# A change to a kernel

A Trainium2 kernel in raw Bass. Each change is traced through the code before it is run; then its result is given, and at the end why.

## The inputs

From the reference program:

~~~python
kernel_name = 'mk_flamingo_gated_d1_seqx_r8_5c1ed3'
~~~

The reference program's inputs, by name, type and shape:

~~~text
x: float32 [32, 128, 128]
ctx_1024: float32 [32, 128, 128]
mask_BxSxS2_bk1: bool [32, 128, 128]
g_xattn: float32 [1]
g_ffn: float32 [1]
L0_xattn_Wq: float32 [128, 128]
L0_xattn_bq: float32 [128]
L0_xattn_Wk: float32 [128, 128]
L0_xattn_bk: float32 [128]
L0_xattn_Wv: float32 [128, 128]
L0_xattn_bv: float32 [128]
L0_xattn_Wo: float32 [128, 128]
L0_xattn_bo: float32 [128]
L0_ffn_Wg: float32 [128, 8]
L0_ffn_bg: float32 [8]
L0_ffn_Wt: float32 [128, 1]
L0_ffn_bt: float32 [1]
L0_ffn_W1: float32 [8, 128, 512]
L0_ffn_b1: float32 [8, 512]
L0_ffn_W2: float32 [8, 512, 128]
L0_ffn_b2: float32 [8, 128]
~~~

## The kernel

This version passes the check below. Parts that the changes do not touch are left out, as marked.

~~~python
from contextlib import ExitStack
import concourse.bass as bass
from concourse import mybir
F32 = mybir.dt.float32
F32R = mybir.dt.float32r
BF16 = mybir.dt.bfloat16
U8 = mybir.dt.uint8
I32 = mybir.dt.int32
ALU = mybir.AluOpType
ACT = mybir.ActivationFunctionType
AX = mybir.AxisListType
P = 128
B, S, D = 32, 128, 128
H, HD = 16, 8
E, FF = 8, 512
TOK = B * S
GB = 2
GT = GB * S
NG = B // GB
SLABS, ROWS = 4, 4
# ... lines 21 to 27 left out
HBUF = 8
NGATE = E + 1
EPS = 1e-5
SCALE = float(HD) ** -0.5
# ... lines 32 to 43 stand in the diff
    n_nxt = len(order) - n_prv - n_cur
    at = present.index(what) + 1
    if cur is None and prv is None:
        return at
    if cur is None:
        return n_nxt * NG + n_cur * NG + n_prv * (NG - 1) + at
    if nxt is None:
        return n_nxt * NG + n_cur * (NG - 1) + n_prv * (NG - 2) + at
# ... lines 52 to 59 stand in the diff
    phase_b = ExitStack()
    with ctx:
        def sb(name, shape, dt, stack=ctx):
            return stack.enter_context(nc.sbuf_tensor(name, shape, dt))
        def sem(name):
            return ctx.enter_context(nc.semaphore(name))
        x_all = sb("x_all", [P, B, D], F32)
        x2_high = sb("x2_high", [P, TOK], F32R)
        x2_low = sb("x2_low", [P, TOK], F32R)
# ... lines 69 to 72 left out
        ident = sb("ident_sb", [P, P], F32)
        ident_b = sb("ident_b", [P, P], BF16)
        gates = sb("gates", [P, 2], F32)
        tanh_g = sb("tanh_g", [P, 2], F32)
        def sa(name, shape, dt):
            return sb(name, shape, dt, phase_a)
        k_masked = sa("k_masked", [P, SLABS, ROWS, GT], F32R)
        q_masked = sa("q_masked", [P, SLABS, ROWS, GT], F32R)
        k_stack = sa("k_stack", [P, SLABS, GT], F32R)
        q_stack = sa("q_stack", [P, SLABS, GT], F32R)
        k_cur = sa("k_cur", [P, SLABS, GT], F32R)
        probs = sa("probs", [P, 2, 8 * S], F32)
        v_pad = sa("v_pad", [P, GB, H, 32], F32)
        ctx_sb = sa("ctx_sb", [P, GB, D], F32)
        xn = sa("xn", [P, GB, D], F32)
        xT_high = sa("xT_high", [P, GT], F32R)
# ... lines 89 to 95 stand in the diff
        masked_ident = sa("masked_ident", [P, P], BF16)
        wqk_raw = probs[:, 0, 0:2 * SLABS * P]
        wv_raw = probs[:, 1, 0:P]
        wqk_high = sa("wqk_high", [P, 2 * SLABS * P], F32R)
        wqk_low = sa("wqk_low", [P, 2 * SLABS * P], F32R)
        wv_high = sa("wv_high", [P, P], F32R)
        wv_low = sa("wv_low", [P, P], F32R)
        wo_sb = sa("wo_sb", [P, P], F32)
        bqk = sa("bqk", [P, 2 * SLABS], F32)
        bqk_low = sa("bqk_low", [P, 2 * SLABS], F32)
        low_rows = sa("low_rows_sb", [P, 2 * SLABS], F32)
        bv_row = sa("bv_row", [P, P], F32)
        bo_row = sa("bo_row", [P, P], F32)
        bg_row = sa("bg_row", [P, NGATE], F32)
        wg_sb = sa("wg_sb", [P, NGATE], F32)
# ... lines 111 to 115 left out
        neg_max = sa("neg_max", [P, GB, H], F32)
        max_parts = sa("max_parts", [P, GB, 2 * H], F32R)
        maxT = sa("maxT", [2 * H, GT], F32R)
        headsT = sa("headsT", [P, GB, 2 * P], F32)
        sums_r = sa("sums_r", [P, GB * H], F32)
        merged = sa("merged", [P, GB * H, HD], F32)
        mergedT = sa("mergedT", [P, GT], F32)
        x_biased = sa("x_biased", [P, GB, D], F32)
# ... lines 124 to 126 left out
        x2n = sa("x2n", [P, GB, D], F32)
        x2T = sa("x2T_sb", [P, GT], F32)
        w_raw = sa("w_raw", [P, 512], F32)
        logits = sa("logits", [P, B, NGATE], F32)
# ... lines 131 to 144 left out
        w_row = sbb("w_row", [P, 2, BT], F32)
        weighted = sbb("weighted", [P, 2, BT], F32)
        yT = sbb("yT", [P, BT], F32)
        y_out = sbb("y_out", [P, TPB, D], F32)
# ... lines 149 to 156 stand in the diff
        ps_w = psum_b.enter_context(nc.psum_tensor("ps_w", [P, BT], F32))
        ps_t = psum_b.enter_context(nc.psum_tensor("ps_t", [P, TPB, D], F32))
        ps_y = psum_b.enter_context(nc.psum_tensor("ps_y", [P, 2, BT], F32))
        psum_b.close()
        psum_g = ExitStack()
        ps_wT = psum_g.enter_context(nc.psum_tensor("ps_wT", [P, 4, 1024], BF16))
        psum_g.close()
        x_in = sem("x_in")
        x_rest_in = sem("x_rest_in")
        waited = sem("waited")
        wts_in = sem("wts_in")
        ctx_in = sem("ctx_in")
# ... lines 169 to 171 left out
        const_pool = sem("const_pool")
# ... lines 173 to 178 left out
        ln1_done = sem("ln1_done")
        pad_done = sem("pad_done")
        xn_scaled = sem("xn_scaled")
# ... lines 182 to 189 stand in the diff
        pv_done = [sem("pv0_done"), sem("pv1_done")]
        headsT_done = sem("headsT_done")
        km_in = sem("km_in")
        kcur_in = sem("kcur_in")
        qm_in = sem("qm_in")
        max_in = sem("max_in")
        maxhigh_done = sem("maxhigh_done")
        max_done = sem("max_done")
        recip_done = sem("recip_done")
        merged_done = sem("merged_done")
        biased_done = sem("biased_done")
# ... lines 201 to 205 left out
        x2n_done = sem("x2n_done")
        x2T_done = sem("x2T_done")
        x2high_done = sem("x2high_done")
        x2low_done = sem("x2low_done")
# ... lines 210 to 231 left out
        block = ctx.enter_context(nc.Block())
        N_WTS = 14 * 16
        def settle(eng):
# ... lines 235 to 247 stand in the diff
            if not (isinstance(n, int) and n <= 0):
                eng.wait_ge(s, n)
        def fill_T(cur, b):
            return cur * (2 * GB) + (GB + b + 1)
        def fill_N(cur, b):
            return b + 1 if cur is None else cur * (2 * GB) + (2 * GB + b + 1)
        def natural_over(group):
            return group * (2 * GB) + GB
        def loop(eng, body):
# ... lines 257 to 273 left out
        def _(sp):
# ... lines 275 to 287 left out
            sp.dma_start(bo_row[:], a["bo"].partition_broadcast(P)).then_inc(wts_in, 16)
            sp.dma_start(wo_sb[:], a["woT"]).then_inc(wts_in, 16)
            sp.dma_start(wg_sb[:], a["wg"]).then_inc(wts_in, 16)
            sp.dma_start(bg_row[:], a["bg"].partition_broadcast(P)).then_inc(wts_in, 16)
# ... lines 292 to 294 left out
            sp.dma_start(x_all[:, GB:, :], a["x"][GB * S:, :].rearrange("(b p) d -> p b d", p=P)).then_inc(x_rest_in, 16)
            def body(prv, cur, nxt):
                it = (prv, cur, nxt)
# ... lines 298 to 309 stand in the diff
                        settle(sp)
                    else:
                        sp.wait_ge(pad_done, 2)
# ... lines 313 to 321 stand in the diff
                        settle(sp)
                    sp.dma_start(k_cur[:].bitcast(F32), k_stack[:].bitcast(F32)).then_inc(kcur_in, 16)
                    for r in range(ROWS):
                        rows = slice(32 * r, 32 * r + 24)
                        sp.dma_start(q_masked[rows, :, r, :].bitcast(F32), q_stack[rows, :, :].bitcast(F32)).then_inc(qm_in, 16)
                    dyn = prv is not None and not isinstance(prv, int)
                    ahead = cur + 2 if dyn else nxt + 1
                    at = bass.ds(ahead, 1) if dyn else ahead
                    misc_wait_full(sp, "ctxT", it)
                    settle(sp)
                    sp.dma_start(ctx_sb[:], ctx_v[at]).then_inc(ctx_in, 16)
# ... lines 333 to 346 left out
        def _(pool):
# ... lines 348 to 353 left out
            for n, (lo, hi) in enumerate(((0, GB), (GB, B))):
                pool.wait_ge(ln1_aggr, hi)
                nc.gpsimd.tensor_scalar(rstd[:, lo:hi], mean_var[:, lo:hi, 1], EPS, 1.0, ALU.add, ALU.mult).then_inc(ln1_pool, 1)
# ... lines 357 to 359 left out
                nc.gpsimd.tensor_tensor(shift[:, lo:hi], mean_var[:, lo:hi, 0], rstd[:, lo:hi], ALU.mult).then_inc(ln1_pool, 1)
                pool.wait_ge(ln1_pool, 4 * n + 3)
                nc.gpsimd.tensor_scalar(shift[:, lo:hi], shift[:, lo:hi], -1.0, 0.0, ALU.mult, ALU.add).then_inc(ln1_pool, 1)
                pool.wait_ge(ln1_pool, 4 * n + 4)
                if n == 0:
                    for b in range(GB):
                        nc.gpsimd.tensor_scalar(xn[:, b, :], x_all[:, b, :], rstd[:, b:b + 1], shift[:, b:b + 1],
                                                ALU.mult, ALU.add).then_inc(xn_done, 1)
                    pool.wait_ge(wts_in, N_WTS)
# ... lines 369 to 380 stand in the diff
                                                ALU.mult).then_inc(xn_scaled, 1)
                        pool.wait_ge(xn_scaled, cur + 1)
# ... lines 383 to 388 stand in the diff
                    nc.gpsimd.tensor_tensor(rstd2[:], rstd2[:], power[:, 0:GB], ALU.pow).then_inc(rstd2_done, 1)
                if nxt is not None:
                    if cur is not None:
                        pool.wait_ge(scores_full[1], natural_over(cur))
                        settle(pool)
# ... lines 394 to 403 stand in the diff
                    pool.wait_ge(wsplit_high, nxt + 1)
                    settle(pool)
                    nc.gpsimd.tensor_tensor(w_low[:, bass.ds(nxt, 1), :], w_raw[:],
                                            w_high[:, bass.ds(nxt, 1), :].bitcast(F32), ALU.subtract).then_inc(wsplit_done, 1)
                    if cur is not None:
# ... lines 409 to 414 stand in the diff
            pool.wait_ge(x2high_done, NG)
            nc.gpsimd.memset(expert_wT[:], 0.0).then_inc(wT_zeroed, 1)
            nc.gpsimd.dma_start(sel_words[:], a["sel"]).then_inc(sel_in, 16)
            pool.wait_ge(sel_in, 16)
            nc.gpsimd.tensor_copy(sel[:].rearrange("p e m -> p (e m)"), sel_words[:].bitcast(U8)).then_inc(sel_done, 1)
            def body_b(g):
                for e in range(1, E):
# ... lines 422 to 424 left out
                    nc.gpsimd.tensor_tensor(yT[:], yT[:], weighted[:, e % 2, :], ALU.add).then_inc(added, 1)
            loop_b(pool, body_b)
        @block.scalar
        def _(act):
            act.wait_ge(wts_in, N_WTS)
            nc.scalar.activation(tanh_g[:], gates[:], ACT.Tanh).then_inc(qk_w_done, 1)
            nc.scalar.activation(wqk_high[:, SLABS * P:], wqk_raw[:, SLABS * P:], ACT.Copy).then_inc(qk_w_done, 1)
            nc.scalar.activation(wqk_high[:, 0:SLABS * P], wqk_raw[:, 0:SLABS * P], ACT.Copy).then_inc(qk_w_done, 1)
            nc.scalar.activation(wv_high[:], wv_raw, ACT.Copy).then_inc(qk_w_done, 1)
            nc.scalar.activation(ident_b[:], ident[:], ACT.Copy).then_inc(const_act, 1)
            nc.scalar.activation(masked_ident[:], ident[:], ACT.Copy, scale=MASKED).then_inc(const_act, 1)
            def exp_half(cur, b, u):
                act.wait_ge(scores_full[u], fill_T(cur, b))
                wait_count(act, pv_done[u], cur * GB + b)
                nc.scalar.activation(probs[:, u, :], scores[:, 2 * u:2 * u + 2, :].rearrange("p a c -> p (a c)"),
# ... lines 440 to 476 stand in the diff
            nc.scalar.activation(g_thr[:], logits[:, :, E], ACT.Exp, scale=-1.0).then_inc(g_act, 1)
            act.wait_ge(wT_zeroed, 1)
            for q in range(4):
                act.wait_ge(g_full, q + 1)
                nc.scalar.activation(expert_wT[0:3 * E, 1024 * q:1024 * (q + 1)], ps_wT[0:3 * E, q, :], ACT.Copy).then_inc(g_copied, 1)
            wait_spare_loads(act)
            def body_b(g):
                for j in range(CH):
# ... lines 485 to 487 left out
                    nc.scalar.activation(h_sb[:, j % HBUF, :], ps_h[:, j % 4, :], ACT.Gelu_apprx_tanh,
                                         bias=b1_sb[:, j:j + 1]).then_inc(h_done, 1)
# ... lines 490 to 495 left out
        def _(dve):
            def ln1(lo, hi):
                for t in range(lo, hi):
                    nc.vector.bn_stats(stats[:, t, :], x_all[:, t, :]).then_inc(ln1_stats, 1)
                for t in range(lo, hi):
                    dve.wait_ge(ln1_stats, t + 1)
                    nc.vector.bn_aggr(mean_var[:, t, :], stats[:, t, :]).then_inc(ln1_aggr, 1)
            nc.vector.memset(q_masked[:].bitcast(F32), 0.0).then_inc(pad_done, 1)
            nc.vector.memset(k_masked[:].bitcast(F32), 0.0).then_inc(pad_done, 1)
            dve.wait_ge(x_in, 16)
            ln1(0, GB)
            dve.wait_ge(wts_in, N_WTS)
            nc.vector.tensor_tensor(bqk_low[:], bqk[:], low_rows[:], ALU.mult).then_inc(bias_low_done, 1)
            dve.wait_ge(qk_w_done, 4)
            nc.vector.tensor_tensor(wqk_low[:], wqk_raw, wqk_high[:].bitcast(F32), ALU.subtract).then_inc(qk_w_done, 1)
            nc.vector.tensor_tensor(wv_low[:], wv_raw, wv_high[:].bitcast(F32), ALU.subtract).then_inc(qk_w_done, 1)
            def max_half(cur, b, u):
                dve.wait_ge(scores_full[u], fill_N(cur, b))
                nc.vector.tensor_reduce(neg_max[:, b, 8 * u:8 * u + 8],
                                        scores[:, 2 * u:2 * u + 2, :].rearrange("p a (r k) -> p (a r) k", k=S),
# ... lines 516 to 549 stand in the diff
                        settle(dve)
                        t = bass.ds(prv * GB + b, 1)
# ... lines 552 to 599 stand in the diff
                    settle(dve)
                    nc.vector.bn_aggr(mean_var2[:, b, :], stats2[:, b, :]).then_inc(aggr2_done, 1)
                dve.wait_ge(aggr2_done, prv * GB + GB)
                nc.vector.tensor_scalar(rstd2[:], mean_var2[:, :, 1], EPS, None, ALU.add).then_inc(var2_done, 1)
            loop(dve, body)
            steps = [0]
            def step(ins):
                steps[0] += 1
                ins.then_inc(g_dve, 1)
                dve.wait_ge(g_dve, steps[0])
            wide = [P, B, E]
# ... lines 611 to 649 left out
            def body_b(g):
                def high(j):
                    dve.wait_ge(h_done, g * CH + (j + 1))
                    wait_count(dve, w2_done, g * CH + (j - HBUF + 1))
                    V.tensor_copy(h_high[:, j % HBUF, :], h_sb[:, j % HBUF, :]).then_inc(high2_done, 1)
# ... lines 655 to 659 left out
                for j in range(CH):
                    if j + 1 < CH:
                        high(j + 1)
                    low(j)
                    if j == 2 and not (isinstance(g, int) and g == 0):
# ... lines 665 to 670 left out
            finish(NB - 1)
        @block.tensor
        def _(pe):
# ... lines 674 to 773 stand in the diff
                    dst = scores[:, s, :].rearrange("p (r q) -> p r q", r=ROWS)
                    mm(dst, k_cur[:, s, b * S:(b + 1) * S], q_masked[:, s, :, b * S:(b + 1) * S], start=True, stop=False)
                    ins = mm(dst, mask_cur[:, b, :], masked_ident[:].unsqueeze(1).to_broadcast([P, ROWS, P]),
                             start=False, stop=True)
# ... lines 778 to 807 stand in the diff
            pe.wait_ge(g_dve, 20)
            for q in range(4):
                for k in range(8):
                    ins = nc.tensor.transpose(ps_wT[0:3 * E, q, k * P:(k + 1) * P], w_parts[:, 8 * q + k, :], ident_b[:])
                ins.then_inc(g_full, 1)
# ... lines 813 to 815 left out
            pe.wait_ge(x2low_done, NG)
            pe.wait_ge(x2high_done, NG)
            def second(g, j):
# ... lines 819 to 823 left out
                dst = ps_y[:, e % 2, :]
                cols = slice(f * P, (f + 1) * P)
# ... lines 826 to 828 left out
            def untranspose(g):
                pe.wait_ge(added, (g + 1) * (E - 1))
                wait_count(pe, t_read, g)
                for t in range(TPB):
                    ins = nc.tensor.transpose(ps_t[:, t, :], yT[:, t * P:(t + 1) * P], ident[:])
                ins.then_inc(t_full, 1)
            def body_b(g):
                for j in range(CH):
# ... lines 837 to 839 left out
                    cols = slice(f * P, (f + 1) * P)
# ... lines 841 to 855 left out
def kernel(**inputs):
# ... lines 857 to 860 left out
    def stack(w, axis_last):
        w = w.reshape(SLABS, ROWS, HD, axis_last)
        out = np.zeros((SLABS, ROWS, COMBOS, HD, axis_last), w.dtype)
        for c in range(3):
            out[:, :, c] = w
# ... lines 866 to 872 stand in the diff
    sel = np.zeros((P, E, P), np.uint8)
    for e in range(E):
        for j in range(3):
            sel[E * j + e, e, :] = 1
    w2 = v["L0_ffn_W2"].reshape(E, FC, P, D).transpose(0, 2, 1, 3).reshape(E, P, FC * D)
    arrays = {
        "x": v["x"].reshape(TOK, D),
        "ctx": v["ctx_1024"].reshape(TOK, D),
        "mask": v["mask_BxSxS2_bk1"].view(np.int32),
        "wqk": np.concatenate([stack(v["L0_xattn_Wq"], D).T, stack(v["L0_xattn_Wk"], D).T], 1),
        "bqk": np.concatenate([bk.reshape(SLABS, P), bq.reshape(SLABS, P)], 0).T,
        "low_rows": low.reshape(2 * SLABS, P).T,
# ... lines 885 to 909 left out
~~~

## The check

Each version is built for the chip and then run in the instruction-level simulator with its race detector on. The run must end, and the outputs must be finite and agree with the reference within bounds. A version can fail by a data race, a semaphore race, a deadlock, NaN or inf, wrong values, a read of memory that it has not written, or a refusal by the build. The simulator fills memory that was never written with NaN and refuses most reads of bytes that still belong to an earlier tile.

## Change 1, to the kernel above

~~~diff
--- before.py
+++ after.py
@@ -32,12 +32,16 @@
 MASKED = -(2.0 ** 126)
 MAX_THRESHOLD = 0.125
 NW = 2 * E
-BANK0 = ["xT", "p0", "p2", "p3", "p5", "p7", "heads"]
-BANK1 = ["ctxT", "p1", "max", "p4", "p6", "v", "merged", "wo", "x2T", "gate"]
+BANKS = [["max", "p23", "x2T", "gate", "merged"],
+         ["ctxT", "p01", "p67", "heads"],
+         ["xT", "p45", "v", "wo"]]
 OF_CUR = {"max", "heads", "merged", "wo"}
 OF_PRV = {"x2T", "gate"}
-def fills(order, what, it):
+def bank_of(what):
+    return [what in order for order in BANKS].index(True)
+def fills(what, it):
     prv, cur, nxt = it
+    order = BANKS[bank_of(what)]
     present = [w for w in order if (prv if w in OF_PRV else cur if w in OF_CUR else nxt) is not None]
     n_prv = sum(w in OF_PRV for w in order)
     n_cur = sum(w in OF_CUR for w in order)
@@ -52,8 +56,6 @@
     if prv is None:
         return n_nxt + at
     return cur * len(order) + (n_nxt - n_prv + at)
-def bank_of(what):
-    return 0 if what in BANK0 else 1
 def gated_block(nc, a):
     ctx = ExitStack()
     phase_a = ExitStack()
@@ -89,7 +91,7 @@
         xT_low = sa("xT_low", [P, GT], F32R)
         ctxT_high = sa("ctxT_high", [P, GT], F32R)
         ctxT_low = sa("ctxT_low", [P, GT], F32R)
-        part = sa("part", [P, 2, GT], F32R)
+        part = sa("part", [P, 4, GT], F32R)
         mask_words = sa("mask_words", [P, GB, S // 4], I32)
         mask_nxt = sa("mask_nxt", [P, GB, S], BF16)
         mask_cur = sa("mask_cur", [P, GB, S], BF16)
@@ -149,8 +151,8 @@
         phase_b.close()
         psum_a = ExitStack()
         scores = psum_a.enter_context(nc.psum_tensor("scores", [P, 4, 512], F32))
-        misc = psum_a.enter_context(nc.psum_tensor("misc", [P, 2, 512], F32))
-        heads = psum_a.enter_context(nc.psum_tensor("heads", [P, GB, 512], F32))
+        misc = psum_a.enter_context(nc.psum_tensor("misc", [P, 3, 512], F32))
+        heads = psum_a.enter_context(nc.psum_tensor("heads", [P, GB, 256], F32))
         psum_a.close()
         psum_b = ExitStack()
         ps_h = psum_b.enter_context(nc.psum_tensor("ps_h", [P, 4, BT], F32))
@@ -182,8 +184,8 @@
         xn_done = sem("xn_done")
         high_done = sem("high_done")
         part_done = sem("part_done")
-        misc_full = [sem("misc0_full"), sem("misc1_full")]
-        misc_read = [sem("misc0_read"), sem("misc1_read")]
+        misc_full = [sem("misc0_full"), sem("misc1_full"), sem("misc2_full")]
+        misc_read = [sem("misc0_read"), sem("misc1_read"), sem("misc2_read")]
         scores_full = [sem("scores0_full"), sem("scores1_full")]
         scores_read = [sem("scores0_read"), sem("scores1_read")]
         probs_done = [sem("probs0_done"), sem("probs1_done")]
@@ -235,13 +237,13 @@
             eng.sem_inc(waited, 1)
         def misc_wait_full(eng, what, it):
             k = bank_of(what)
-            eng.wait_ge(misc_full[k], fills([BANK0, BANK1][k], what, it))
+            eng.wait_ge(misc_full[k], fills(what, it))
         def misc_wait_read(eng, what, it):
             k = bank_of(what)
-            eng.wait_ge(misc_read[k], fills([BANK0, BANK1][k], what, it))
+            eng.wait_ge(misc_read[k], fills(what, it))
         def misc_wait_free(eng, what, it):
             k = bank_of(what)
-            n = fills([BANK0, BANK1][k], what, it)
+            n = fills(what, it)
             if not (isinstance(n, int) and n == 1):
                 eng.wait_ge(misc_read[k], n - 1)
         def wait_count(eng, s, n):
@@ -298,12 +300,13 @@
                 if cur is not None:
                     misc_wait_read(sp, "max", it)
                     settle(sp)
-                    for r in range(ROWS):
-                        for j in range(2):
-                            sp.dma_start(q_masked[32 * r + 24 + j:32 * r + 25 + j, :, r, :].bitcast(F32),
-                                         maxT[H * j + SLABS * r:H * j + SLABS * r + SLABS, :].bitcast(F32)).then_inc(max_in, 16)
-                if nxt is not None:
-                    misc_wait_read(sp, "p3", it)
+                    for j in range(2):
+                        sp.dma_start(q_masked[24 + j:25 + j, :, :, :].rearrange("p s r q -> p (s r) q").bitcast(F32),
+                                     maxT[H * j:H * j + H, :].bitcast(F32)).then_inc(max_in, 16)
+                if nxt is not None:
+                    misc_wait_read(sp, "p01", it)
+                    settle(sp)
+                    misc_wait_read(sp, "p23", it)
                     settle(sp)
                     if cur is not None:
                         sp.wait_ge(scores_full[1], natural_over(cur))
@@ -313,9 +316,9 @@
                     for r in range(ROWS):
                         rows = slice(32 * r, 32 * r + 32)
                         sp.dma_start(k_masked[rows, :, r, :].bitcast(F32), k_stack[rows, :, :].bitcast(F32)).then_inc(km_in, 16)
-                    misc_wait_read(sp, "p6", it)
+                    misc_wait_read(sp, "p45", it)
                     settle(sp)
-                    misc_wait_read(sp, "p7", it)
+                    misc_wait_read(sp, "p67", it)
                     settle(sp)
                     if cur is not None:
                         sp.wait_ge(scores_full[1], fill_T(cur, GB - 1))
@@ -369,12 +372,11 @@
                     pool.wait_ge(qk_w_done, 1)
                     nc.gpsimd.tensor_scalar(bo_row[:], bo_row[:], tanh_g[:, 0:1], 0.0, ALU.mult, ALU.add).then_inc(const_pool, 1)
             def body(prv, cur, nxt):
-                it = (prv, cur, nxt)
                 if nxt is not None:
                     if cur is not None:
                         last = {None: (None, None, 0), 0: (None, 0, 1)}.get(prv if prv is None or isinstance(prv, int) else "x")
-                        n = fills(BANK0, "xT", last) if last else (cur - 1) * len(BANK0) + fills(BANK0, "xT", (0, 0, 0))
-                        pool.wait_ge(misc_full[0], n)
+                        k = bank_of("xT")
+                        pool.wait_ge(misc_full[k], fills("xT", last) if last else (cur - 1) * len(BANKS[k]) + fills("xT", (0, 0, 0)))
                         settle(pool)
                         ts = bass.ds(cur * GB + GB, GB)
                         nc.gpsimd.tensor_tensor(xn[:], x_all[:, ts, :], rstd[:, ts].unsqueeze(2).to_broadcast([P, GB, D]),
@@ -383,6 +385,9 @@
                         settle(pool)
                         nc.gpsimd.tensor_tensor(xn[:], xn[:], shift[:, ts].unsqueeze(2).to_broadcast([P, GB, D]),
                                                 ALU.add).then_inc(xn_done, GB)
+                if cur is not None:
+                    nc.gpsimd.tensor_tensor(x_biased[:], x_all[:, bass.ds(cur * GB, GB), :],
+                                            bo_row[:].unsqueeze(1).to_broadcast([P, GB, D]), ALU.add).then_inc(biased_done, 1)
                 if prv is not None:
                     pool.wait_ge(var2_done, prv + 1)
                     settle(pool)
@@ -394,10 +399,6 @@
                     pool.wait_ge(mask_in, 16 * nxt + 16)
                     settle(pool)
                     nc.gpsimd.tensor_copy(mask_nxt[:], mask_words[:].bitcast(U8)).then_inc(masknxt_done, 1)
-                if cur is not None:
-                    nc.gpsimd.tensor_tensor(x_biased[:], x_all[:, bass.ds(cur * GB, GB), :],
-                                            bo_row[:].unsqueeze(1).to_broadcast([P, GB, D]), ALU.add).then_inc(biased_done, 1)
-                if nxt is not None:
                     pool.wait_ge(w_in, 16 * nxt + 16)
                     settle(pool)
                     nc.gpsimd.tensor_copy(w_high[:, bass.ds(nxt, 1), :], w_raw[:]).then_inc(wsplit_high, 1)
@@ -409,6 +410,11 @@
                         pool.wait_ge(scores_full[1], fill_T(cur, GB - 1))
                         settle(pool)
                     nc.gpsimd.tensor_copy(mask_cur[:], mask_words[:].bitcast(U8)).then_inc(maskcur_done, 1)
+                if prv is not None:
+                    pool.wait_ge(x2high_done, prv + 1)
+                    settle(pool)
+                    nc.gpsimd.tensor_tensor(x2_low[:, bass.ds(prv * GT, GT)], x2T[:],
+                                            x2_high[:, bass.ds(prv * GT, GT)].bitcast(F32), ALU.subtract).then_inc(x2low_done, 1)
             pool.wait_ge(const_pool, 5)
             loop(pool, body)
             wait_spare_loads(pool)
@@ -440,37 +446,53 @@
                                      ACT.Exp, scale=SCALE).then_inc(scores_read[u], 1)
             def body(prv, cur, nxt):
                 it = (prv, cur, nxt)
-                if nxt is not None:
-                    misc_wait_full(act, "xT", it)
-                    nc.scalar.activation(xT_high[:], misc[:, 0, 0:GT], ACT.Copy).then_inc(high_done, 1)
-                    misc_wait_full(act, "ctxT", it)
-                    nc.scalar.activation(ctxT_high[:], misc[:, 1, 0:GT], ACT.Copy).then_inc(high_done, 1)
+                def high(dst, what):
+                    misc_wait_full(act, what, it)
+                    nc.scalar.activation(dst[:], misc[:, bank_of(what), 0:GT], ACT.Copy).then_inc(high_done, 1)
+                def parts(i):
+                    what = f"p{i}{i + 1}"
+                    misc_wait_full(act, what, it)
+                    if i >= SLABS:
+                        misc_wait_read(act, f"p{i - 4}{i - 3}", it)
+                    for k in range(2):
+                        nc.scalar.activation(part[:, (i + k) % 4, :], misc[:, bank_of(what), k * GT:(k + 1) * GT], ACT.Identity,
+                                             scale=low_rows[:, i + k:i + k + 1],
+                                             bias=bqk_low[:, i + k:i + k + 1]).then_inc(part_done, 1)
+                if nxt is not None:
+                    high(ctxT_high, "ctxT")
+                if cur is not None:
+                    misc_wait_full(act, "max", it)
+                    wait_count(act, max_in, cur * 32)
+                    nc.scalar.activation(maxT[:], misc[0:2 * H, bank_of("max"), 0:GT], ACT.Copy).then_inc(misc_read[0], 1)
+                if nxt is not None:
+                    high(xT_high, "xT")
                     if cur is None:
                         act.wait_ge(bias_low_done, 1)
-                for i in range(2 * SLABS):
-                    if i == SLABS - 1 and cur is not None:
-                        misc_wait_full(act, "max", it)
-                        wait_count(act, max_in, cur * (2 * ROWS * 16))
-                        nc.scalar.activation(maxT[:], misc[0:2 * H, 1, 0:GT], ACT.Copy).then_inc(misc_read[1], 1)
-                    if nxt is not None:
-                        misc_wait_full(act, f"p{i}", it)
-                        nc.scalar.activation(part[:, i % 2, :], misc[:, bank_of(f"p{i}"), 0:GT], ACT.Identity,
-                                             scale=low_rows[:, i:i + 1], bias=bqk_low[:, i:i + 1]).then_inc(part_done, 1)
-                if cur is not None:
-                    for b in range(GB):
-                        for u in range(2):
-                            exp_half(cur, b, u)
-                    for b in range(GB):
-                        act.wait_ge(pv_done[1], cur * GB + (b + 1))
-                        nc.scalar.activation(headsT[:, b, :], heads[:, b, 0:2 * P], ACT.Copy).then_inc(headsT_done, 1)
-                    misc_wait_full(act, "merged", it)
-                    nc.scalar.activation(mergedT[:], misc[:, 1, 0:GT], ACT.Copy).then_inc(misc_read[1], 1)
+                    parts(0)
+                    parts(2)
+                if cur is not None:
+                    exp_half(cur, 0, 0)
+                if nxt is not None:
+                    parts(4)
+                if cur is not None:
+                    exp_half(cur, 0, 1)
+                if nxt is not None:
+                    parts(6)
+                if cur is not None:
+                    exp_half(cur, 1, 0)
+                    exp_half(cur, 1, 1)
                 if prv is not None:
                     misc_wait_full(act, "x2T", it)
                     wait_count(act, x2low_done, prv)
-                    nc.scalar.activation(x2T[:], misc[:, 1, 0:GT], ACT.Copy).then_inc(misc_read[1], 1)
+                    nc.scalar.activation(x2T[:], misc[:, bank_of("x2T"), 0:GT], ACT.Copy).then_inc(misc_read[0], 1)
+                if prv is not None:
                     misc_wait_read(act, "x2T", it)
                     nc.scalar.activation(x2_high[:, bass.ds(prv * GT, GT)], x2T[:], ACT.Copy).then_inc(x2high_done, 1)
+                if cur is not None:
+                    act.wait_ge(pv_done[1], cur * GB + GB)
+                    nc.scalar.activation(headsT[:], heads[:], ACT.Copy).then_inc(headsT_done, 1)
+                    misc_wait_full(act, "merged", it)
+                    nc.scalar.activation(mergedT[:], misc[:, bank_of("merged"), 0:GT], ACT.Copy).then_inc(misc_read[0], 1)
             loop(act, body)
             act.wait_ge(g_dve, 2)
             nc.scalar.activation(g_exp[:], g_exp[:], ACT.Exp).then_inc(g_act, 1)
@@ -516,34 +538,31 @@
                                         AX.X, ALU.max, negate=True).then_inc(scores_read[u], 1)
             def body(prv, cur, nxt):
                 it = (prv, cur, nxt)
-                if nxt is not None:
-                    misc_wait_full(dve, "xT", it)
+                def stacks(i):
+                    k = bank_of(f"p{i}{i + 1}")
+                    dve.wait_ge(part_done, nxt * (2 * SLABS) + (i + 2))
+                    for j in (i, i + 1):
+                        dst = (k_stack if j < SLABS else q_stack)[:, j % SLABS, :]
+                        ins = nc.vector.scalar_tensor_tensor(dst, misc[:, k, (j - i) * GT:(j - i + 1) * GT], bqk[:, j:j + 1],
+                                                             part[:, j % 4, :].bitcast(F32), ALU.add, ALU.subtract)
+                    ins.then_inc(misc_read[k], 1)
+                if nxt is not None:
+                    misc_wait_full(dve, "ctxT", it)
                     dve.wait_ge(high_done, 2 * nxt + 1)
-                    nc.vector.tensor_tensor(xT_low[:], misc[:, 0, 0:GT], xT_high[:].bitcast(F32), ALU.subtract).then_inc(misc_read[0], 1)
+                    nc.vector.tensor_tensor(ctxT_low[:], misc[:, bank_of("ctxT"), 0:GT], ctxT_high[:].bitcast(F32), ALU.subtract).then_inc(misc_read[1], 1)
                     dve.wait_ge(high_done, 2 * nxt + 2)
-                    nc.vector.tensor_tensor(ctxT_low[:], misc[:, 1, 0:GT], ctxT_high[:].bitcast(F32), ALU.subtract).then_inc(misc_read[1], 1)
+                    nc.vector.tensor_tensor(xT_low[:], misc[:, bank_of("xT"), 0:GT], xT_high[:].bitcast(F32), ALU.subtract).then_inc(misc_read[2], 1)
                 if prv is not None:
                     for b in range(GB):
                         nc.vector.bn_stats(stats2[:, b, :], x_all[:, bass.ds(prv * GB + b, 1), :].rearrange("p b d -> p (b d)")).then_inc(stats2_done, 1)
+                    second_norm_var(prv)
                 if nxt is not None:
                     wait_count(dve, km_in, nxt * (ROWS * 16))
                     wait_count(dve, kcur_in, nxt * 16)
                     wait_count(dve, qm_in, nxt * (ROWS * 16))
-                    for i in range(2 * SLABS):
-                        dve.wait_ge(part_done, nxt * (2 * SLABS) + (i + 1))
-                        dst = (k_stack if i < SLABS else q_stack)[:, i % SLABS, :]
-                        k = bank_of(f"p{i}")
-                        nc.vector.scalar_tensor_tensor(dst, misc[:, k, 0:GT], bqk[:, i:i + 1],
-                                                       part[:, i % 2, :].bitcast(F32), ALU.add, ALU.subtract).then_inc(misc_read[k], 1)
-                        if i == SLABS - 1 and prv is not None:
-                            second_norm_var(prv)
-                elif prv is not None:
-                    second_norm_var(prv)
-                if nxt is not None:
-                    if cur is None:
-                        dve.wait_ge(x_rest_in, 16)
-                        ln1(GB, B)
-                        dve.wait_ge(const_pool, 4)
+                    stacks(0)
+                    stacks(2)
+                    stacks(4)
                 if prv is not None:
                     for b in range(GB):
                         dve.wait_ge(rstd2_done, prv + 1)
@@ -552,48 +571,49 @@
                         nc.vector.tensor_scalar(x2n[:, b, :], x_all[:, t, :].rearrange("p b d -> p (b d)"),
                                                 mean_var2[:, b, 0:1], rstd2[:, b:b + 1], ALU.subtract, ALU.mult).then_inc(x2n_done, 1)
                 if nxt is not None:
+                    stacks(6)
+                    if cur is None:
+                        dve.wait_ge(x_rest_in, 16)
+                        ln1(GB, B)
+                        dve.wait_ge(const_pool, 4)
+                if prv is not None:
+                    misc_wait_full(dve, "gate", it)
+                    nc.vector.tensor_tensor(logits[:, bass.ds(prv * GB, GB), :],
+                                            misc[:, bank_of("gate"), 0:GB * NGATE].rearrange("p (b e) -> p b e", e=NGATE),
+                                            bg_row[:].unsqueeze(1).to_broadcast([P, GB, NGATE]), ALU.add).then_inc(misc_read[0], 1)
+                if nxt is not None:
+                    max_half(cur, 0, 0)
                     misc_wait_full(dve, "v", it)
                     if cur is not None:
                         dve.wait_ge(pv_done[1], cur * GB + GB)
                     for b in range(GB):
                         dst = bass.AP(v_pad, b * H * 32, [[GB * H * 32, P], [64, H // 2], [48, 2], [1, HD]])
-                        ins = nc.vector.tensor_tensor(dst, misc[:, 1, b * D:(b + 1) * D].rearrange("p (h o d) -> p h o d", o=2, d=HD),
+                        ins = nc.vector.tensor_tensor(dst, misc[:, bank_of("v"), b * D:(b + 1) * D].rearrange("p (h o d) -> p h o d", o=2, d=HD),
                                                       bv_row[:].rearrange("p (h o d) -> p h o d", o=2, d=HD), ALU.add)
-                    ins.then_inc(misc_read[1], 1)
-                    max_half(cur, 0, 0)
+                    ins.then_inc(misc_read[2], 1)
                     max_half(cur, 0, 1)
                 if cur is not None:
                     misc_wait_full(dve, "heads", it)
-                    hv = misc[:, 0, :].rearrange("p (bh c) -> p bh c", c=16)
+                    hv = misc[:, bank_of("heads"), :].rearrange("p (bh c) -> p bh c", c=16)
                     nc.vector.reciprocal(sums_r[:].unsqueeze(2), hv[:, :, 8:9]).then_inc(recip_done, 1)
                     dve.wait_ge(recip_done, cur + 1)
                     nc.vector.tensor_tensor(merged[:], hv[:, :, 0:HD], sums_r[:].unsqueeze(2).to_broadcast([P, GB * H, HD]),
-                                            ALU.mult).then_inc(misc_read[0], 1)
+                                            ALU.mult).then_inc(misc_read[1], 1)
                 if nxt is not None:
                     max_half(cur, 1, 0)
                 if cur is not None:
                     misc_wait_full(dve, "wo", it)
                     dve.wait_ge(biased_done, cur + 1)
                     nc.vector.scalar_tensor_tensor(x_all[:, bass.ds(cur * GB, GB), :].rearrange("p b d -> p (b d)"),
-                                                   misc[:, 1, 0:GT], tanh_g[:, 0:1], x_biased[:].rearrange("p b d -> p (b d)"),
-                                                   ALU.mult, ALU.add).then_inc(misc_read[1], 1)
+                                                   misc[:, bank_of("wo"), 0:GT], tanh_g[:, 0:1], x_biased[:].rearrange("p b d -> p (b d)"),
+                                                   ALU.mult, ALU.add).then_inc(misc_read[2], 1)
                 if nxt is not None:
                     max_half(cur, 1, 1)
-                    src = neg_max[:].rearrange("p b (s r) -> p b s r", r=ROWS)
-                    mp = max_parts[:].rearrange("p b (j r s) -> p b j s r", j=2, r=ROWS)
                     for u in range(2):
                         dve.wait_ge(scores_read[u], fill_N(cur, GB - 1))
-                    nc.vector.tensor_copy(mp[:, :, 0], src).then_inc(maxhigh_done, 1)
+                    nc.vector.tensor_copy(max_parts[:, :, 0:H], neg_max[:]).then_inc(maxhigh_done, 1)
                     dve.wait_ge(maxhigh_done, nxt + 1)
-                    nc.vector.tensor_tensor(mp[:, :, 1], src, mp[:, :, 0].bitcast(F32), ALU.subtract).then_inc(max_done, 1)
-                if prv is not None:
-                    dve.wait_ge(x2high_done, prv + 1)
-                    nc.vector.tensor_tensor(x2_low[:, bass.ds(prv * GT, GT)], x2T[:],
-                                            x2_high[:, bass.ds(prv * GT, GT)].bitcast(F32), ALU.subtract).then_inc(x2low_done, 1)
-                    misc_wait_full(dve, "gate", it)
-                    nc.vector.tensor_tensor(logits[:, bass.ds(prv * GB, GB), :],
-                                            misc[:, 1, 0:GB * NGATE].rearrange("p (b e) -> p b e", e=NGATE),
-                                            bg_row[:].unsqueeze(1).to_broadcast([P, GB, NGATE]), ALU.add).then_inc(misc_read[1], 1)
+                    nc.vector.tensor_tensor(max_parts[:, :, H:2 * H], neg_max[:], max_parts[:, :, 0:H].bitcast(F32), ALU.subtract).then_inc(max_done, 1)
             def second_norm_var(prv):
                 for b in range(GB):
                     dve.wait_ge(stats2_done, prv * GB + (b + 1))
@@ -674,100 +694,102 @@
             mm = nc.tensor.matmul
             def body(prv, cur, nxt):
                 it = (prv, cur, nxt)
-                if nxt is not None:
+                def turn(what, src, rows=P):
+                    k = bank_of(what)
+                    misc_wait_free(pe, what, it)
+                    for b in range(GB):
+                        ins = nc.tensor.transpose(misc[0:rows, k, b * S:(b + 1) * S], src(b), ident[:])
+                    ins.then_inc(misc_full[k], 1)
+                def project(i):
+                    what = f"p{i}{i + 1}"
+                    k = bank_of(what)
+                    misc_wait_free(pe, what, it)
+                    src_h, src_l = (ctxT_high, ctxT_low) if i < SLABS else (xT_high, xT_low)
+                    for j in (i, i + 1):
+                        at = (j + SLABS) % (2 * SLABS) * P
+                        cols = slice(at, at + P)
+                        dst = misc[:, k, (j - i) * GT:(j - i + 1) * GT]
+                        mm(dst, wqk_high[:, cols], src_h[:], start=True, stop=False)
+                        mm(dst, wqk_high[:, cols], src_l[:], start=False, stop=False)
+                        ins = mm(dst, wqk_low[:, cols], src_h[:], start=False, stop=True)
+                    ins.then_inc(misc_full[k], 1)
+                if nxt is not None:
+                    pe.wait_ge(ctx_in, nxt * 16 + 16)
+                    turn("ctxT", lambda b: ctx_sb[:, b, :])
                     pe.wait_ge(xn_done, nxt * GB + GB)
-                    misc_wait_free(pe, "xT", it)
-                    for b in range(GB):
-                        ins = nc.tensor.transpose(misc[:, 0, b * S:(b + 1) * S], xn[:, b, :], ident[:])
-                    ins.then_inc(misc_full[0], 1)
-                    pe.wait_ge(ctx_in, nxt * 16 + 16)
-                    misc_wait_free(pe, "ctxT", it)
-                    for b in range(GB):
-                        ins = nc.tensor.transpose(misc[:, 1, b * S:(b + 1) * S], ctx_sb[:, b, :], ident[:])
-                    ins.then_inc(misc_full[1], 1)
+                    turn("xT", lambda b: xn[:, b, :])
                     if cur is None:
                         pe.wait_ge(qk_w_done, 6)
-                for i in range(2 * SLABS):
-                    if i == SLABS - 1 and cur is not None:
-                        pe.wait_ge(max_done, cur + 1)
-                        misc_wait_free(pe, "max", it)
-                        for b in range(GB):
-                            ins = nc.tensor.transpose(misc[0:2 * H, 1, b * S:(b + 1) * S], max_parts[:, b, :].bitcast(F32), ident[:])
-                        ins.then_inc(misc_full[1], 1)
-                    if nxt is not None:
-                        if i == 0:
-                            misc_wait_read(pe, "ctxT", it)
-                        if i == SLABS:
-                            misc_wait_read(pe, "xT", it)
-                        misc_wait_free(pe, f"p{i}", it)
-                        src_h, src_l = (ctxT_high, ctxT_low) if i < SLABS else (xT_high, xT_low)
-                        cols = slice(((i + SLABS) % (2 * SLABS)) * P, ((i + SLABS) % (2 * SLABS) + 1) * P)
-                        k = bank_of(f"p{i}")
-                        dst = misc[:, k, 0:GT]
-                        mm(dst, wqk_high[:, cols], src_h[:], start=True, stop=False)
-                        mm(dst, wqk_high[:, cols], src_l[:], start=False, stop=False)
-                        mm(dst, wqk_low[:, cols], src_h[:], start=False, stop=True).then_inc(misc_full[k], 1)
+                if cur is not None:
+                    pe.wait_ge(max_done, cur + 1)
+                    turn("max", lambda b: max_parts[:, b, :].bitcast(F32), 2 * H)
+                if nxt is not None:
+                    misc_wait_read(pe, "ctxT", it)
+                    project(0)
+                    project(2)
+                    misc_wait_read(pe, "xT", it)
+                    project(4)
                 if cur is not None:
                     pe.wait_ge(kcur_in, cur * 16 + 16)
                     pe.wait_ge(qm_in, cur * (ROWS * 16) + ROWS * 16)
-                    pe.wait_ge(max_in, cur * (2 * ROWS * 16) + 2 * ROWS * 16)
+                    pe.wait_ge(max_in, cur * 32 + 32)
                     pe.wait_ge(maskcur_done, cur + 1)
                     transposed(cur, 0, 0)
                     transposed(cur, 0, 1)
+                if nxt is not None:
+                    project(6)
+                if cur is not None:
                     transposed(cur, 1, 0)
                     values(cur, 0, 0)
                     transposed(cur, 1, 1)
                     values(cur, 0, 1)
+                if prv is not None:
+                    pe.wait_ge(x2n_done, prv * GB + GB)
+                    turn("x2T", lambda b: x2n[:, b, :])
                 if nxt is not None:
                     misc_wait_free(pe, "v", it)
                     for b in range(GB):
-                        dst = misc[:, 1, b * D:(b + 1) * D]
+                        dst = misc[:, bank_of("v"), b * D:(b + 1) * D]
                         h_, l_ = ctxT_high[:, b * S:(b + 1) * S], ctxT_low[:, b * S:(b + 1) * S]
                         mm(dst, h_, wv_high[:], start=True, stop=False)
                         mm(dst, l_, wv_high[:], start=False, stop=False)
                         ins = mm(dst, h_, wv_low[:], start=False, stop=True)
-                    ins.then_inc(misc_full[1], 1)
+                    ins.then_inc(misc_full[2], 1)
                 if cur is not None:
                     values(cur, 1, 0)
+                if nxt is not None:
+                    natural(it, 0, 0)
+                if cur is not None:
                     values(cur, 1, 1)
-                if nxt is not None:
-                    natural(it, 0)
-                if cur is not None:
-                    pe.wait_ge(headsT_done, cur * GB + GB)
+                if prv is not None:
+                    misc_wait_read(pe, "x2T", it)
+                    misc_wait_free(pe, "gate", it)
+                    for b in range(GB):
+                        ins = mm(misc[:, bank_of("gate"), b * NGATE:(b + 1) * NGATE], x2T[:, b * S:(b + 1) * S], wg_sb[:], start=True, stop=True)
+                    ins.then_inc(misc_full[0], 1)
+                if nxt is not None:
+                    natural(it, 0, 1)
+                if cur is not None:
                     misc_wait_free(pe, "heads", it)
+                    pe.wait_ge(headsT_done, cur + 1)
                     for b in range(GB):
                         for k in range(2):
-                            ins = nc.tensor.transpose(misc[:, 0, (2 * b + k) * P:(2 * b + k + 1) * P],
+                            ins = nc.tensor.transpose(misc[:, bank_of("heads"), (2 * b + k) * P:(2 * b + k + 1) * P],
                                                       headsT[:, b, k * P:(k + 1) * P], ident[:])
-                    ins.then_inc(misc_full[0], 1)
+                    ins.then_inc(misc_full[1], 1)
                 if nxt is not None:
                     natural(it, 1, 0)
                 if cur is not None:
                     misc_wait_read(pe, "heads", it)
-                    misc_wait_free(pe, "merged", it)
-                    for b in range(GB):
-                        ins = nc.tensor.transpose(misc[:, 1, b * S:(b + 1) * S],
-                                                  merged[:, b * H:(b + 1) * H, :].rearrange("p h d -> p (h d)"), ident[:])
-                    ins.then_inc(misc_full[1], 1)
+                    turn("merged", lambda b: merged[:, b * H:(b + 1) * H, :].rearrange("p h d -> p (h d)"))
                 if nxt is not None:
                     natural(it, 1, 1)
                 if cur is not None:
                     misc_wait_read(pe, "merged", it)
                     misc_wait_free(pe, "wo", it)
                     for b in range(GB):
-                        ins = mm(misc[:, 1, b * D:(b + 1) * D], mergedT[:, b * S:(b + 1) * S], wo_sb[:], start=True, stop=True)
-                    ins.then_inc(misc_full[1], 1)
-                if prv is not None:
-                    pe.wait_ge(x2n_done, prv * GB + GB)
-                    misc_wait_free(pe, "x2T", it)
-                    for b in range(GB):
-                        ins = nc.tensor.transpose(misc[:, 1, b * S:(b + 1) * S], x2n[:, b, :], ident[:])
-                    ins.then_inc(misc_full[1], 1)
-                    misc_wait_read(pe, "x2T", it)
-                    misc_wait_free(pe, "gate", it)
-                    for b in range(GB):
-                        ins = mm(misc[:, 1, b * NGATE:(b + 1) * NGATE], x2T[:, b * S:(b + 1) * S], wg_sb[:], start=True, stop=True)
-                    ins.then_inc(misc_full[1], 1)
+                        ins = mm(misc[:, bank_of("wo"), b * D:(b + 1) * D], mergedT[:, b * S:(b + 1) * S], wo_sb[:], start=True, stop=True)
+                    ins.then_inc(misc_full[2], 1)
             def transposed(cur, b, u):
                 pe.wait_ge(scores_read[u], fill_T(cur, b) - 1)
                 for s in (2 * u, 2 * u + 1):
@@ -778,30 +800,27 @@
                 ins.then_inc(scores_full[u], 1)
             def values(cur, b, k):
                 pe.wait_ge(scores_read[k], fill_T(cur, b))
-                if k == 0:
-                    wait_count(pe, headsT_done, (cur - 1) * GB + (b + 1))
+                if b == 0 and k == 0:
+                    wait_count(pe, headsT_done, cur)
                 for o in range(2):
                     for t in range(4):
                         hh = 2 * t + o
                         ins = mm(heads[32 * t:32 * t + 32, b, k * P:(k + 1) * P], v_pad[:, b, 8 * k + hh, :],
                                  probs[:, k, hh * S:(hh + 1) * S], start=(o == 0), stop=(o == 1))
                 ins.then_inc(pv_done[k], 1)
-            def natural(it, b, half=None):
+            def natural(it, b, u):
                 prv, cur, nxt = it
-                if b == 0:
+                if b == 0 and u == 0:
                     pe.wait_ge(km_in, nxt * (ROWS * 16) + ROWS * 16)
-                    misc_wait_read(pe, "p7", it)
-                    misc_wait_read(pe, "p6", it)
+                    misc_wait_read(pe, "p45", it)
+                    misc_wait_read(pe, "p67", it)
                     pe.wait_ge(masknxt_done, nxt + 1)
-                for s in range(SLABS) if half is None else (2 * half, 2 * half + 1):
-                    u = s // 2
-                    if s % 2 == 0:
-                        wait_count(pe, scores_read[u], fill_N(cur, b) - 1)
+                wait_count(pe, scores_read[u], fill_N(cur, b) - 1)
+                for s in (2 * u, 2 * u + 1):
                     dst = scores[:, s, :].rearrange("p (r k) -> p r k", r=ROWS)
                     mm(dst, q_stack[:, s, b * S:(b + 1) * S], k_masked[:, s, :, b * S:(b + 1) * S], start=True, stop=False)
                     ins = mm(dst, masked_ident[:], mask_nxt[:, b, :].unsqueeze(1).to_broadcast([P, ROWS, S]), start=False, stop=True)
-                    if s % 2:
-                        ins.then_inc(scores_full[u], 1)
+                ins.then_inc(scores_full[u], 1)
             pe.wait_ge(wts_in, N_WTS)
             pe.wait_ge(const_act, 2)
             loop(pe, body)
@@ -866,7 +885,7 @@
         return out.reshape(SLABS * P, axis_last)
     bq = stack(v["L0_xattn_bq"].reshape(D, 1), 1).reshape(SLABS, ROWS, COMBOS, HD)
     bk = stack(v["L0_xattn_bk"].reshape(D, 1), 1).reshape(SLABS, ROWS, COMBOS, HD)
-    bk[:, :, 3, 0:2] = 1.0
+    bk[:, 0, 3, 0:2] = 1.0
     low = np.zeros((2, SLABS, ROWS, COMBOS, HD), np.float32)
     low[0, :, :, 1] = 1.0
     low[1, :, :, 2] = 1.0
~~~

### Trace

1. Hunks in order.
- `BANKS`/`fills`: three `misc` banks replace two; fill order per bank is bank 0 max, p23, x2T, gate, merged; bank 1 ctxT, p01, p67, heads; bank 2 xT, p45, v, wo.
- `part` gets 4 slots.
- `misc` 3 banks, `heads` `[P, GB, 256]`; a third semaphore pair.
- SP: two max DMAs, waits on pair names.
- Pool: `x_biased` moves ahead of the `prv` block; `x2_low` comes to Pool.
- ACT: paired parts, interleaved exps, one headsT copy.
- DVE: `stacks`, early norm variance, gate before `max_half`, straight `max_parts`.
- PE: `turn`, `project`, new order, `natural` by halves.
- Host: `bk[:, 0, 3, 0:2]`.

2. PSUM space: scores 4 banks, misc 3, heads 2*256*4 = 2048 bytes, 1 bank. The total is 8 of 8.

3. Fill counts against PE order. PE issues ctxT, xT, max, p01, p23, p45, p67, x2T, v, gate, heads, merged, wo. Split by bank this equals `BANKS`. Bank 2: the prologue fills xT, p45, v (3); the trip (None,0,1) has xT at `n_nxt + at` = 3+1 = 4. Steady trips add 4 for bank 2, which matches.

4. Does sharing one bank for both b in `heads` break accumulation? In `values`, `o` is outer; each quadrant 32t gets one start, then one accumulating matmul into the same columns, before the next start there. The Trainium skill's PSUM page makes the cleared region bank times written quadrant, and no group is left half done. ACT reads after `pv_done[1] >= cur*GB+GB`; PE's next write waits `headsT_done >= cur`. Ordered.

5. Max rows. `max_parts[:, :, 0:H]` keeps head order s*4+r; `q_masked[24+j]` rearranged `(s r)` has 16 rows of 256, and the source is `maxT[16j:16j+16]`, 16 by 256. The ones in K sit at partitions 24 and 25 in every slab, and transposed scores multiply them by rows 24, 25 of all four r blocks. `qm` copies touch rows 32r..32r+23 only. Two DMAs give 32 a trip, and both waits use 32. Values agree.

6. `part` slots: p45 uses slots 0, 1 after `misc_wait_read` of p01; p67 uses 2, 3 after p23. The next trip's p01 is behind the ctxT read that DVE issues after its older stacks. Closed for these slots.

7. Deadlock by the new DVE order: DVE waits gate before `max_half(cur,0,0)`. PE reaches gate after natural(0,0) and values(1,1). natural(0,0) needs `scores_read[0] >= 4cur+4`, supplied by exp on ACT; values(1,1) needs exp(1,1); gate needs ACT's x2T copy, which comes after those exps. None needs DVE beyond `stacks(6)`, whose x2n needs Pool's `rstd2`, fed by `second_norm_var` earlier. No cycle. v's DVE read needs values(1,1), which PE issues before natural(0,1). No cycle either.

8. `x_biased` is one buffer. The writer is Pool, `x_biased[:] = x_all + bo_row`, then `biased_done`; the reader is DVE in wo, with `dve.wait_ge(biased_done, cur + 1)`. That orders write before read. What orders the write for cur after the read for cur-1? Before the change Pool first ran the `prv` block, `pool.wait_ge(var2_done, prv + 1)` with prv = cur-1. DVE issued the variance of group cur-1 after wo(cur-1), with stats and aggregate waits between, so the wait covered the read. Now the write precedes that wait.

9. Run it by hand. Trip (None,0,1): Pool does xn(1), writes x_biased(0), `biased_done` = 1, then masks and weights, the last wait being `scores_full[1] >= fill_T(0,1)` = 0+2+1+1 = 4, that is transposed(0,1,1). There is no `prv` block. Trip (0,1,2): Pool waits `misc_full[2] >= fills("xT", (None,0,1))` = 4, which is xT of group 1 at the start of the previous trip, already met. It waits `xn_scaled` on its own work, then writes x_biased(1). PE, after transposed(0,1,1), still has values, naturals, heads, merged and wo(0) to do, with exps and DVE maxima between. DVE reads x_biased(0) only after wo(0). Nothing printed makes Pool wait for that read.

10. Could another Pool wait cover it indirectly? `w_in` and `mask_in` waits in trip 0 are for nxt = 1; their SP loads are partly left out, but wo(0) depends on the same trip's PE work. In trip 0, Pool's mask wait is `natural_over(0)` = 2, the prologue naturals. In a middle trip, cur = 5, Pool's earlier trip waited `x2high_done >= 4`, i.e. group 3, which ACT does before headsT(4); wo(4) is later. No cover. The last trip with cur = 15 has nxt None, so even the xT wait is gone and the write is freer still.

11. The effect: Pool overwrites x_biased(0) with group 1's rows while DVE has yet to read them, an unordered write and read between two engines. If the simulation went on, x_all for group 0 would be wrong as well.

12. Remaining places. Trip (14,15,None) ends DVE with wo(15) writing `x_all`; trip (15,None,None) begins with `bn_stats` on those rows and has no wait. The removed x2_low and gate instructions used to stand between. The Vector engine page warns that a same-engine read after write is not safe without a semaphore, so this is a second unordered pair.

13. x2_low on Pool: `x2T` and `x2_high` are read after `x2high_done >= prv+1`; ACT rewrites x2T after `x2low_done >= prv`. The operands are SBUF, legal for Pool. `mergedT`, `merged` and `headsT` rewrites follow a PE fill that comes after their last reads.

14. Weighing: the x_biased hazard is present from the second steady trip on every schedule, since no wait links it, and the detector should meet it before outputs are compared. The `bn_stats` pair comes only at the tail. Forecast: a data race on `x_biased` between Pool's write for group cur and DVE's wo read for group cur-1.

Verdict before the run: it fails with a data race (chance of passing: 5 in 100).

### Result

The version failed with a data race.

~~~text
RaceCondition: Single-core race (core 0)
READ(x_biased) without proper synchronization with prior op WRITE(x_biased) which is Pool instruction #34, but this READ is only synchronized with Pool instructions through #28.
Prior Instruction I-324 :  PL TensorTensor out=[dt.float32@x_biased_set:[[256, 128], [1, 256]]] in=[dt.float32@x_all_set+256:[[4096, 128], [1, 256]], dt.float32@bo_row_set:[[128, 128], [0, 2], [1, 128]]] op=AluOpType.add  update:S[biased_done]++1
Current Instruction I-1419 : DVE TensorScalarPtr wait:S[biased_done]>=1 out=[dt.float32@x_all_set:[[4096, 128], [1, 256]]] in=[dt.float32@misc_set+1024:[[1536, 128], [1, 256]], dt.float32@tanh_g_set:[[2, 128], [1, 1]], dt.float32@x_biased_set:[[256, 128], [1, 256]]] op0=AluOpType.mult reverse0=False op1=AluOpType.add reverse1=False apply_transpose=False is_tensor_scalar_addr=False is_scalar_tensor_tensor=True is_tensor_tensor_scan=False negate_second_output=False  update:S[misc2_read]++1
~~~

## Trying a fix

Steps 8 to 11 found it: Pool #34, the next `x_biased` write, is unordered with DVE I-1419's read, synchronized only through #28. Waiting on `var2_done` before that write restores the order. Step 12's `bn_stats` pair needs DVE to await `wo`'s `misc_read[2]` when `nxt` is None.

~~~diff
--- before.py
+++ after.py
@@ -386,10 +386,11 @@
                         nc.gpsimd.tensor_tensor(xn[:], xn[:], shift[:, ts].unsqueeze(2).to_broadcast([P, GB, D]),
                                                 ALU.add).then_inc(xn_done, GB)
+                if prv is not None:
+                    pool.wait_ge(var2_done, prv + 1)
+                    settle(pool)
                 if cur is not None:
                     nc.gpsimd.tensor_tensor(x_biased[:], x_all[:, bass.ds(cur * GB, GB), :],
                                             bo_row[:].unsqueeze(1).to_broadcast([P, GB, D]), ALU.add).then_inc(biased_done, 1)
                 if prv is not None:
-                    pool.wait_ge(var2_done, prv + 1)
-                    settle(pool)
                     nc.gpsimd.tensor_tensor(rstd2[:], rstd2[:], power[:, 0:GB], ALU.pow).then_inc(rstd2_done, 1)
                 if nxt is not None:
@@ -608,4 +609,6 @@
                                                    misc[:, bank_of("wo"), 0:GT], tanh_g[:, 0:1], x_biased[:].rearrange("p b d -> p (b d)"),
                                                    ALU.mult, ALU.add).then_inc(misc_read[2], 1)
+                    if nxt is None:
+                        misc_wait_read(dve, "wo", it)
                 if nxt is not None:
                     max_half(cur, 1, 1)
~~~

In each trip with `prv`, DVE issues the variance after the previous `wo`, so `var2_done` orders the read before Pool's overwrite. That variance needs no new `x_biased`, so no cycle appears. The tail wait counts 48 + 15 + 1 = 64 reads in bank 2, exactly all of them. The remaining risk is an aliasing or ordering fault in left-out lines, since `x2_low` moved to Pool. Chance of passing: 80 in 100.

The patched version passed the check.

The run confirms that the patched version passes; it was not run on a chip. The patch cures the fault: Pool's next `x_biased` write again follows `var2_done`, and so the earlier `wo` read. It keeps the write ahead of the `rstd2` work and the mask copies, but gives up its overlap with DVE's variance. The tail wait for 64 reads follows from the code; no run tested that hunk alone.

## Why change 1 failed

The deciding rule comes from the code: a single buffer needs its last reader ordered before the next writer on another engine, here by a wait. Before the change, `pool.wait_ge(var2_done, prv + 1)` gave it, since DVE computed that variance after the `wo` read.

The Trainium skill's overview says engines run in parallel and synchronize only through semaphores, so a chip could add group 1's rows into group 0. That was not run.

The trace in hindsight. The forecast before the first run was right, and steps 8 and 9, which decided it, hold. Step 10 rested partly on left-out SP loads, and the loop driver is not printed either; the result settles, for group 0's read, the doubt whether any indirect wait covered it. Step 12's second fault, `bn_stats` after `wo` of group 15, was reported by no run. The patched version orders it: when `nxt` is None, DVE waits for `misc_read[2]` at 64 right after that `wo`.

To carry over. When a write to a single buffer is moved earlier in an engine's stream, list the waits it used to follow, and check that one of them, or a new one, still proves the previous group's read on the other engine is over.
